# A change to a kernel

A Trainium2 kernel in raw Bass. Each change is traced through the code before it is run; then its result is given, and at the end why.

## The inputs

The reference program's inputs, by name, type and shape:

~~~text
x: float32 [32, 56, 256]
ctx_2048: float32 [32, 1500, 256]
mask_BxS2_bf1: bool [32, 1500]
mask_Bx1xSxS2_ff0: float32 [32, 1, 56, 1500]
L0_xattn_ln1_w: float32 [256]
L0_xattn_ln1_b: float32 [256]
L0_xattn_q_w: float32 [256, 256]
L0_xattn_q_b: float32 [256]
L0_xattn_k_w: float32 [256, 256]
L0_xattn_k_b: float32 [256]
L0_xattn_v_w: float32 [256, 256]
L0_xattn_v_b: float32 [256]
L0_xattn_cproj_w: float32 [256, 256]
L0_xattn_cproj_b: float32 [256]
L0_xattn_ln2_w: float32 [256]
L0_xattn_ln2_b: float32 [256]
L0_xattn_fc_w: float32 [256, 1024]
L0_xattn_fc_b: float32 [1024]
L0_xattn_proj_w: float32 [1024, 256]
L0_xattn_proj_b: float32 [256]
L1_xattn_Wq: float32 [256, 256]
L1_xattn_bq: float32 [256]
L1_xattn_Wk: float32 [256, 64]
L1_xattn_bk: float32 [64]
L1_xattn_Wv: float32 [256, 64]
L1_xattn_bv: float32 [64]
L1_xattn_Wo: float32 [256, 256]
L1_xattn_bo: float32 [256]
L1_xattn_gamma: float32 [256]
L1_xattn_beta: float32 [256]
~~~

## The kernel

This version passes the check below. Parts that the changes do not touch are left out, as marked.

~~~python
from contextlib import ExitStack
import numpy as np
import concourse.bass as bass
from concourse import mybir
F32 = mybir.dt.float32
BF16 = mybir.dt.bfloat16
U8 = mybir.dt.uint8
ALU = mybir.AluOpType
ACT = mybir.ActivationFunctionType
AX = mybir.AxisListType
B, LQ, D, LK = 32, 56, 256, 1500
TOK = B * LQ
KT = D // 128
KP = 128
NKT = -(-LK // KP)
LKP = NKT * KP
NCH, CH = 3, 500
HU = 8
COLS = HU * LQ
SLOTS = NKT
INNER = 4 * D
# ... lines 22 to 28 stand in the diff
CHUNK = 4 * SUB
NCHUNK = TOK // CHUNK
class Layer:
    def __init__(self, n, heads, kv_heads, eps):
        self.n, self.heads, self.kv, self.eps = n, heads, kv_heads, eps
        self.hd = D // heads
        self.ub = heads // HU
        self.upi = 2 * self.ub
        self.nu = B * self.ub
        self.hk = HU * kv_heads // heads
        self.m_row = 97 if n == 0 else 104
        self.kvd = kv_heads * self.hd
        self.second = 64 if n == 0 else LQ
        self.krows = min(128, self.kvd)
        self.scale = float(self.hd) ** -0.5
        if n == 0:
# ... lines 45 to 50 stand in the diff
L1 = Layer(1, 32, 8, 1e-6)
def wait(eng, sem, n, apart=False):
    if not isinstance(n, int):
        eng.wait_ge(sem, n)
        if apart:
            eng.nop(nofuse=True)
    elif n > 0:
# ... lines 58 to 68 stand in the diff
        def sb(name, shape, dt):
            return ctx.enter_context(nc.sbuf_tensor(P + name, shape, dt))
        def pb(name, shape, dt=F32):
            return ctx.enter_context(nc.psum_tensor(P + name, shape, dt))
        def sem(name):
            return ctx.enter_context(nc.semaphore(P + name))
        stack_k = [sb(f"stack_k{i}", [128, HK, LKP], BF16) for i in range(4)]
        stack_q = [sb(f"stack_q{i}", [128, HU, LQ], BF16) for i in range(4)]
        ctxt = [sb(f"ctxt{i}", [128, KT, LK], F32) for i in range(2)]
        k32 = [sb(f"k32_{i}", [128, 4 * KP if first else LK], F32) for i in range(2)]
        k_rest = sb("k_rest", [128, 4 * KP if first else LK], F32)
# ... lines 80 to 86 stand in the diff
        identb = sb("identb", [128, 128], BF16)
        pair_max = [sb(f"pair_max{i}", [128, 4, NCH], F32) for i in range(2)]
        row_max = sb("row_max", [128, 4], F32)
        max_rest = sb("max_rest", [128, 4], F32)
        neg_parts = [sb(f"neg_parts{i}", [128, 4, 3], BF16) for i in range(2)]
        neg_rows = [sb(f"neg_rows{i}", [3, HU, LQ], BF16) for i in range(2)]
        if not first:
            v_t = [sb(f"v_t{i}", [128, LKP], F32) for i in range(2)]
        if first:
            kmask_sb = [sb(f"kmask{i}", [128, LK], U8) for i in range(2)]
            bias_row = [sb(f"bias_row{i}", [1, LK], BF16) for i in range(2)]
        else:
            mask_f = sb("mask_f", [128, LK], F32)
            mask_rest = sb("mask_rest", [128, LK], F32)
            mask_p = [sb(f"mask_p{i}", [128, LK], BF16) for i in range(2)]
            mask_p2 = [sb(f"mask_p2_{i}", [128, LK], BF16) for i in range(2)]
            mask_01 = [sb(f"mask_01_{i}", [128, LK], F32) for i in range(2)]
            stack_m = [sb(f"stack_m{i}", [128, LKP], BF16) for i in range(2)]
# ... lines 105 to 107 left out
        pv = [pb(f"pv{i}", [128, 512]) for i in range(2)]
# ... lines 109 to 116 left out
        s_ot = [sem(f"o_t_stored{i}") for i in range(2)]
        s_scored = sem("exp_tile_scored")
        s_exp = sem("exp_done")
        s_pv = sem("probs_used")
        s_otc = sem("o_t_copied")
# ... lines 122 to 133 left out
        else:
            s_mf = sem("mask_loaded")
            s_ms = sem("mask_steps")
            s_m01 = sem("mask_01_done")
            s_m2 = sem("mask_p2_done")
            s_stm = sem("stack_m_loaded")
        def is_in(i, v, total=NU, per=UPI):
            return not isinstance(i, int) or 0 <= per * i + v < total
# ... lines 142 to 180 left out
        loads = [(w_sb[:, :, 0, :], wk.rearrange("(k p) n -> p k n", p=128)),
# ... lines 182 to 184 left out
        for s in range(4):
            loads.append((stack_k[s][128 - k_const.shape[0]:, :, 0:LK],
                          k_const.unsqueeze(1).to_broadcast([k_const.shape[0], HK, LK])))
            loads.append((stack_q[s][CR:, :, :], q_const.rearrange("p (h q) -> p h q", h=HU)))
        if not first:
            loads.append((i2[:], i2_d[:]))
        MEMSETS = 11 if first else 18
        KSTEPS = 4 * NCH
        def ready(eng):
            eng.wait_ge(s_const, 16 * len(loads))
# ... lines 195 to 197 left out
        def _(sp):
            for dst, src in loads:
                sp.dma_start(dst, src).then_inc(s_const, 16)
            ready(sp)
            def load_ctx(n, x):
                sp.dma_start(ctxt[x][:], ctx_t[n].rearrange("(k p) s -> p k s", p=128)).then_inc(s_ctx[x], 16)
                if first:
                    sp.dma_start(kmask_sb[x][:], kmask[n].rearrange("(o s) -> o s", o=1).to_broadcast([128, LK])
                                 ).then_inc(s_ctx[x], 16)
            load_ctx(0, 0)
# ... lines 208 to 225 stand in the diff
                        sp.dma_start(stack_q[w % 4][M:M + 3, :, :], neg_rows[w % 2][:]).then_inc(s_neg[w % 2], 16)
                    if is_in(i, v + 3):
                        w = v + 3
                        s = w % 4
                        wb = w // UB
                        wait(sp, s_scored, SLOTS * (UPI * i + w - 3), apart=True)
                        if first:
                            wait(sp, s_kstore[w % 2], 16 * (q(i, w, 2) + 1), apart=True)
                            wait(sp, s_bias, 2 * i + wb + 1, apart=True)
                            sp.dma_start(stack_k[s][96:97, :, 0:LK],
                                         bias_row[wb % 2][:].unsqueeze(1).to_broadcast([1, HK, LK])
                                         ).then_inc(s_stack[s], 16)
                            src_k = key_dram[w % 4]
                        else:
                            wait(sp, s_kstore[wb % 2], 16 * (i + wb // 2 + 1), apart=True)
                            wait(sp, s_m2, 2 * i + wb + 1, apart=True)
                            sp.dma_start(stack_k[s][CR:CR + LQ, :, 0:LK],
                                         mask_p2[wb % 2][0:LQ, :].unsqueeze(1).to_broadcast([LQ, HK, LK])
                                         ).then_inc(s_stack[s], 16)
                            src_k = key_dram[wb % 2, (w % UB) * HK * HD:(w % UB + 1) * HK * HD]
                        src_k = src_k.rearrange("(d h) p n -> d p h n", d=HD)
                        col = (2 * i + wb) * LQ
                        for r in range(6):
                            sp.dma_start(stack_k[s][r * HD:(r + 1) * HD, :, 0:LK],
                                         src_k[:, K_PART[r]]).then_inc(s_stack[s], 16)
                        sp.dma_start(stack_q[s][0:CR, :, :],
# ... lines 252 to 257 stand in the diff
                            wait(sp, s_vd, NKT * (n - 1), apart=True)
                        else:
                            wait(sp, s_kd, NCH * (n - 1), apart=True)
                            wait(sp, s_vt, NCH * (n - 1), apart=True)
                        load_ctx(n, (b + 1) % 2)
                    if first and is_in(i, v + 4):
                        w = v + 4
                        wait(sp, s_kp, KSTEPS * (UPI * i + w + 1), apart=True)
# ... lines 266 to 268 left out
            for p in range(2):
                sp.wait_ge(s_ot[p], 16 * (NU // 2))
        @block.gpsimd
        def _(pool):
            for x in range(2):
                nc.gpsimd.memset(v_sb[x][:], 1.0).then_inc(s_init, 1)
            for x in range(4):
                nc.gpsimd.memset(stack_k[x][:, :, LK:LKP], 0.0).then_inc(s_init, 1)
            if not first:
                for t in (mask_f, mask_01[0], mask_01[1]):
                    nc.gpsimd.memset(t[:], 0.0).then_inc(s_init, 1)
                for x in range(2):
                    nc.gpsimd.memset(stack_m[x][:], 0.0).then_inc(s_init, 1)
                    nc.gpsimd.memset(v_t[x][:, LK:LKP], 0.0).then_inc(s_init, 1)
            ready(pool)
            def split_keys(i, w, x, n, slot, free):
                rows = ly.krows
# ... lines 286 to 298 left out
            def body(i):
                for v in range(UPI):
# ... lines 301 to 304 left out
                    if first:
                        if v % UB == 0:
                            wait(pool, s_ctx[b % 2], 32 * (i + b // 2 + 2), apart=True)
                            wait(pool, s_stack[(v + 1) % 4], stack_count(i, v + 1), apart=True)
                            nc.gpsimd.tensor_scalar(bias_row[b % 2][:], kmask_sb[b % 2][0:1, :], -1.0, BIG,
                                                    ALU.add, ALU.mult).then_inc(s_bias, 1)
                    elif v % UB == 0:
                        wait(pool, s_mf, 32 * (n + 1), apart=True)
                        wait(pool, s_stm, 32 * n, apart=True)
                        wait(pool, s_ms, 4 * n, apart=True)
                        nc.gpsimd.tensor_scalar(mask_f[:], mask_f[:], -BIG, None, ALU.max).then_inc(s_ms, 1)
                        wait(pool, s_ms, 4 * n + 1, apart=True)
                        nc.gpsimd.tensor_copy(mask_p[0][:], mask_f[:]).then_inc(s_ms, 1)
                        wait(pool, s_ms, 4 * n + 2, apart=True)
                        nc.gpsimd.tensor_tensor(mask_rest[:], mask_f[:], mask_p[0][:], ALU.subtract).then_inc(s_ms, 1)
                        wait(pool, s_ms, 4 * n + 3, apart=True)
                        nc.gpsimd.tensor_copy(mask_p[1][:], mask_rest[:]).then_inc(s_ms, 1)
                    elif v % UB == 1:
                        wait(pool, s_ms, 4 * n + 4, apart=True)
                        wait(pool, s_stack[(v + 2) % 4], stack_count(i, v + 2), apart=True)
                        nc.gpsimd.tensor_tensor(mask_p2[b % 2][:], mask_rest[:], mask_p[1][:],
                                                ALU.subtract).then_inc(s_m2, 1)
                    elif v % UB == 2:
# ... lines 328 to 330 left out
                    else:
                        wait(pool, s_m2, n + 1, apart=True)
                        wait(pool, s_mxd, SLOTS * UB * (n - 1), apart=True)
                        nc.gpsimd.tensor_tensor(mask_01[b % 2][:], mask_f[:], mask_p2[b % 2][:],
                                                ALU.subtract).then_inc(s_m01, 1)
            iterations(pool, body)
        @block.scalar
        def _(act):
            def drain_o(i, v):
                p = v % 2
# ... lines 341 to 350 stand in the diff
                if kind == "V":
                    nc.scalar.copy(v_sb[(b + 1) % 2][0:keys_in(n), n, :, 0:HD],
                                   pj[0:keys_in(n), 0:ly.kvd].rearrange("p (h d) -> p h d", d=HD)).then_inc(s_vd, 1)
                elif kind == "T":
                    nc.scalar.copy(v_sb[(b + 1) % 2][0:KP, 4 * n:4 * n + 4, :, 0:HD],
                                   pj[0:KP, 0:4 * ly.kvd].rearrange("p (t h d) -> p t h d", h=ly.kv, d=HD)).then_inc(s_vd, 1)
                else:
                    nc.scalar.copy(v_t[b % 2][64:128, chunk(n)], pj[64:128, 0:chunk_len(n)]).then_inc(s_vt, 1)
            def body(i):
                k = 0
                for v in range(UPI):
                    for slot in range(SLOTS):
                        if is_in(i, v):
                            t = SLOTS * (UPI * i + v) + slot
                            act.wait_ge(s_scored, t + 1)
                            wait(act, s_pv, t + 1 - NPR)
                            n = SLOTS * v + slot
                            nc.scalar.activation(probs[n % NPR][0:KP, :], ex[n % 2][0:KP, 0:COLS],
                                                 ACT.Exp).then_inc(s_exp, 1)
                        if slot == 2 and is_in(i, v) and is_in(i, v - 1):
# ... lines 371 to 376 left out
            drain_o(NI - 1, UPI - 1)
        @block.vector
        def _(dve):
            for x in range(2):
                nc.vector.memset(pv[x][:], 0.0).then_inc(s_init, 1)
# ... lines 382 to 384 left out
            nc.vector.tensor_copy(identb[:], ident[:]).then_inc(s_identb, 1)
            def bank_event(i, v, kind, n, k):
                b = v // UB
                wait(dve, s_pjf, pj_base(i) + k + 1)
                if kind == "K":
                    if first:
# ... lines 391 to 395 left out
                        nc.vector.scalar_tensor_tensor(
                            out=key, in0=pj[:, 0:chunk_len(n)], scalar=bk_sb[:, w % UB:w % UB + 1],
                            in1=kmask_sb[b % 2][:, chunk(n)], op0=ALU.add, op1=ALU.mult).then_inc(s_kd, 1)
                        wait(dve, s_kd, NCH * (UPI * i + w) + n + 1)
# ... lines 400 to 412 left out
                else:
                    wait(dve, s_neg[(v + 1) % 2], 16 * q(i, v + 1, 2))
                    nc.vector.tensor_copy(
                        neg_rows[(v + 1) % 2][:].rearrange("p (a h) q -> p a h q", h=2),
                        pj[0:3, :].rearrange("p (a c) -> p a c", a=4)[:, :, 0:2 * ly.second].rearrange(
                            "p a (h q) -> p a h q", h=2)[:, :, :, 0:LQ]).then_inc(s_ng, 1)
            def body(i):
                k = 0
                for v in range(UPI):
                    for slot in range(SLOTS):
                        if is_in(i, v + 2):
# ... lines 424 to 426 left out
                            bank = mx[(SLOTS * w + slot) % NMX]
                            dst = pair_max[w % 2][:, pair, c:c + 1]
                            wait(dve, s_mxs, t + 1, apart=not first)
                            if first:
                                nc.vector.tensor_reduce(dst, bank[:, 0:CH], AX.X, ALU.max).then_inc(s_mxd, 1)
                            else:
                                wb = w // UB
                                if slot == 0 and w % UB == 0:
                                    wait(dve, s_m01, 2 * i + wb + 1, apart=True)
# ... lines 436 to 443 left out
                    if is_in(i, v + 2):
# ... lines 445 to 447 left out
                        wait(dve, s_mxd, SLOTS * (UPI * i + w + 1))
                        nc.vector.tensor_reduce(row_max[:], pair_max[w % 2][:], AX.X, ALU.max).then_inc(s_rm, 1)
                        wait(dve, s_rm, g + 1)
                        wait(dve, s_ng, UPI * i + w - 1)
                        nc.vector.tensor_scalar(parts[:, :, 0], row_max[:], -1.0, None, ALU.mult).then_inc(s_rm, 1)
                        wait(dve, s_rm, g + 2)
                        nc.vector.scalar_tensor_tensor(out=max_rest[:], in0=row_max[:], scalar=-1.0, in1=parts[:, :, 0],
                                                       op0=ALU.mult, op1=ALU.subtract).then_inc(s_rm, 1)
# ... lines 456 to 462 left out
        def _(pe):
            ready(pe)
            pe.wait_ge(s_identb, 1)
            def exp_scores(i, v, slot):
                s, b = v % 4, v // UB
                k = SLOTS * v + slot
                bank = ex[k % 2]
                keys = slice(slot * KP, (slot + 1) * KP)
                if slot == 0:
                    wait(pe, s_neg[v % 2], 16 * (q(i, v, 2) + 1))
                    if not first and v % UB == 0:
                        wait(pe, s_stm, 32 * (2 * i + b + 1))
                wait(pe, s_exp, SLOTS * (UPI * i + v) + slot - 1)
                if first:
                    for h in range(HU):
                        mm = nc.tensor.matmul(bank[0:KP, h * LQ:(h + 1) * LQ], stack_k[s][:, h, keys],
                                              stack_q[s][:, h, :], start=True, stop=True, skip_group_check=True)
                else:
                    nc.tensor.matmul(bank[0:KP, 0:COLS], stack_m[b % 2][:, keys], i2[:], start=True, stop=False,
                                     skip_group_check=True)
                    for g in range(HK):
                        n = HU // HK
                        mm = nc.tensor.matmul(bank[0:KP, g * n * LQ:(g + 1) * n * LQ], stack_k[s][:, g, keys],
                                              stack_q[s][:, g * n:(g + 1) * n, :], start=False, stop=True,
                                              skip_group_check=True)
                mm.then_inc(s_scored, 1)
            def max_scores(i, w, slot):
# ... lines 490 to 493 left out
                wait(pe, s_mxd, SLOTS * (UPI * i + w) + slot + 1 - NMX)
                bank = mx[(SLOTS * w + slot) % NMX]
                keys = slice(c * CH, (c + 1) * CH)
                if first:
                    for h in range(2):
                        head = 2 * pair + h
                        mm = nc.tensor.matmul(bank[64 * h:64 * h + LQ, 0:CH], stack_q[s][:, head, :],
                                              stack_k[s][:, head, keys], start=True, stop=True,
                                              skip_group_check=True)
                else:
                    mm = nc.tensor.matmul(bank[0:2 * LQ, 0:CH], stack_q[s][:, 2 * pair:2 * pair + 2, :],
                                          stack_k[s][:, pair // 2, keys], start=True, stop=True)
                mm.then_inc(s_mxs, 1)
            def use_probs(i, v, slot):
                b = v // UB
                k = SLOTS * v + slot
                p = probs[k % NPR]
                bank = pv[v % 2]
                pe.wait_ge(s_exp, SLOTS * (UPI * i + v) + slot + 1)
                if slot == 0:
                    wait(pe, s_otc, UPI * i + v - 1)
# ... lines 515 to 529 stand in the diff
                    v, kind, n = all_events(i)[k - 1]
                elif isinstance(i, int) and i < 0:
                    return
                else:
                    v, kind, n = all_events(i - 1 if isinstance(i, int) else i)[-1]
                    v -= UPI
                b = v // UB
                if kind in "VT":
                    wait(pe, s_vd, ly.v_copies * (2 * i + b + 1) + n + 1)
                elif kind == "K":
                    if not first:
                        wait(pe, s_vt, NCH * (2 * i + b + 2) + n + 1)
                    wait(pe, s_kd, NCH * (UPI * i + v + 4 if first else 2 * i + b + 2) + n + 1)
                else:
                    wait(pe, s_ng, UPI * i + v + 2)
            def bank_event(i, v, kind, n, k):
                b = v // UB
                proj_free(i, k)
                if kind == "V":
                    for kt in range(KT):
                        mm = nc.tensor.matmul(pj[0:keys_in(n), 0:ly.kvd],
                                              ctxt[(b + 1) % 2][:, kt, n * KP:n * KP + keys_in(n)],
                                              w_sb[:, kt, 1, :], start=(kt == 0), stop=(kt == KT - 1))
                    mm.then_inc(s_pjf, 1)
                elif kind == "K":
                    if n == 0 and (not first or v % UB == 0):
                        pe.wait_ge(s_ctx[b % 2], (32 if first else 16) * (i + b // 2 + 2))
                    m = (v % UB) * 128 if first else 0
                    for kt in range(KT):
                        mm = nc.tensor.matmul(pj[:, 0:chunk_len(n)],
                                              w_sb[:, kt].rearrange("p a n -> p (a n)")[:, m:m + 128],
                                              ctxt[b % 2][:, kt, chunk(n)],
                                              start=(kt == 0), stop=(kt == KT - 1))
                    mm.then_inc(s_pjf, 1)
                elif kind == "T":
                    wait(pe, s_vt, NCH * (2 * i + b + 1) + n + 1, apart=True)
                    for t in range(4):
                        at = (4 * n + t) * KP
                        mm = nc.tensor.transpose(pj[0:KP, t * ly.kvd:(t + 1) * ly.kvd],
                                                 v_t[(b + 1) % 2][64:128, at:at + KP], ident[64:128, 64:128])
                    mm.then_inc(s_pjf, 1)
                else:
                    wait(pe, s_np, UPI * i + v + 2)
                    for pair in range(4):
                        mm = nc.tensor.matmul(pj[0:3, pair * 128:(pair + 1) * 128], neg_parts[(v + 1) % 2][:, pair, :],
                                              identb[:], start=True, stop=True, skip_group_check=True)
                    mm.then_inc(s_pjf, 1)
            def body(i):
                k = 0
                for v in range(UPI):
                    for slot in range(SLOTS):
                        if is_in(i, v):
# ... lines 582 to 596 stand in the diff
    def begin(self, i):
        self.i, self.n = i, 0
    def link(self, ins, apart=False):
        ins.then_inc(self.sem, 1)
        self.n += 1
        wait(self.eng, self.sem, self.i * self.per + self.n, apart)
    def end(self):
        assert self.n == self.per, self.n
def row(v, n):
    return v.rearrange("(o n) -> o n", o=1).to_broadcast([128, n])
def row_stats(nc, link, x, eps, stats, aggr, inv_var):
    for s in range(4):
        link(nc.vector.bn_stats(stats[0:SUB, s, :], x[0:SUB, s, :]), apart=True)
        link(nc.vector.bn_aggr(aggr[0:SUB, s, :], stats[0:SUB, s, :]))
    link(nc.vector.tensor_scalar(inv_var[0:SUB, :], aggr[0:SUB, :, 1], eps, None, ALU.add))
    link(nc.vector.reciprocal(inv_var[0:SUB, :], inv_var[0:SUB, :]))
def normalize(nc, link, out, x, aggr, rstd):
    for s in range(4):
        link(nc.vector.tensor_scalar(out[0:SUB, s, :], x[0:SUB, s, :], aggr[0:SUB, s, 0:1], rstd[0:SUB, s:s + 1],
                                     ALU.subtract, ALU.mult))
def transpose_rows(nc, banks, x, ident):
    for kt in range(KT):
        for s in range(4):
            mm = nc.tensor.transpose(banks[kt][:, s * SUB:(s + 1) * SUB], x[0:SUB, s, kt * 128:(kt + 1) * 128],
                                     ident[0:SUB, 0:SUB])
    return mm
def project_queries(nc, banks, w, x_t):
    for m in range(2):
        for kt in range(KT):
            mm = nc.tensor.matmul(banks[m][:, 0:CHUNK], w[:, kt, m * 128:(m + 1) * 128], x_t[:, kt, :],
# ... lines 627 to 635 left out
def store_queries(sp, ly, q_stack, parts, i, s_out):
    rows = HU * ly.hd
    tiles = q_stack.rearrange("(m e) c h t -> e m c h t", e=128 // rows)
    for r in range(6):
        for e in range(128 // rows):
            dst = tiles[e, :, r * ly.hd:(r + 1) * ly.hd, :, bass.ds(i * CHUNK, CHUNK)]
            sp.dma_start(dst.rearrange("m d h t -> (d h) m t"),
                         parts[e * rows:(e + 1) * rows, Q_PART[r], :, :]).then_inc(s_out, 16)
def first_queries(nc, x, ln_w, ln_b, wq, bq, ident_d, q_stack):
    with ExitStack() as ctx:
        def sb(name, shape, dt=F32):
            return ctx.enter_context(nc.sbuf_tensor("q_" + name, shape, dt))
        def sem(name):
            return ctx.enter_context(nc.semaphore("q_" + name))
# ... lines 650 to 654 left out
        w, lw, lb, b, ident = (sb("w", [128, KT, D]), sb("lw", [128, 2]), sb("lb", [128, 2]), sb("b", [128, 2]),
                               sb("ident", [128, 128]))
# ... lines 657 to 661 left out
        s_xn, s_tp, s_xt, s_qp, s_q, s_dve = (sem("x_normed"), sem("x_transposed"), sem("x_t_done"),
                                              sem("queries_projected"), sem("queries_split"), sem("dve_steps"))
        loads = [(w[:], wq.rearrange("(k p) n -> p k n", p=128)), (lw[:], ln_w[:]), (lb[:], ln_b[:]),
# ... lines 665 to 667 left out
        def _(sp):
            for dst, src in loads:
                sp.dma_start(dst, src).then_inc(s_w, 16)
            with sp.Fori(0, NCHUNK) as i:
                sp.dma_start(x_sb[0:SUB], x[bass.ds(i * CHUNK, CHUNK), :].rearrange("(s p) d -> p s d", p=SUB)).then_inc(s_x, 16)
# ... lines 673 to 681 left out
        def _(dve):
            chain = Chain(dve, s_dve, 22)
            dve.wait_ge(s_w, 16 * len(loads))
            with dve.Fori(0, NCHUNK) as i:
# ... lines 686 to 692 left out
                dve.wait_ge(s_tp, i + 1)
# ... lines 694 to 703 left out
        def _(pe):
            pe.wait_ge(s_w, 16 * len(loads))
            with pe.Fori(0, NCHUNK) as i:
                pe.wait_ge(s_xn, i + 1)
                transpose_rows(nc, t_banks, xn, ident).then_inc(s_tp, 1)
                pe.wait_ge(s_xt, i + 1)
                project_queries(nc, q_banks, w, x_t).then_inc(s_qp, 1)
def middle(nc, x, o_t, bv, wc, bc, ln_w, ln_b, wf, bf, wp, bp, wq1, bq1, ident_d, hidden_d, q_stack):
    H, HD = L0.heads, L0.hd
    G = H // 4
    MF = INNER // 128
    with ExitStack() as ctx:
        def sb(name, shape, dt=F32):
            return ctx.enter_context(nc.sbuf_tensor("m_" + name, shape, dt))
        def sem(name):
            return ctx.enter_context(nc.semaphore("m_" + name))
        x_sb = sb("x", [128, 4, D])
        ot_sb = sb("ot", [128, G, CHUNK])
        inv = sb("inv", [128, 4, H])
        bv_sb = sb("bv", [128, KT])
        o_sb = sb("o", [128, 4, D])
# ... lines 725 to 733 left out
        lw, lb, bf_sb, bq_sb, ident = (sb("lw", [128, 2]), sb("lb", [128, 2]), sb("bf", [128, MF]), sb("bq", [128, 2]),
                                       sb("ident", [128, 128]))
        q32, rest = sb("q32", [128, 2, CHUNK]), sb("rest", [128, 2, CHUNK])
        parts = sb("parts", [128, 3, 2, CHUNK], BF16)
        bank = [ctx.enter_context(nc.psum_tensor(f"m_b{i}", [128, 512], F32)) for i in range(8)]
        s_w, s_in, s_out = sem("weights_loaded"), sem("inputs_loaded"), sem("outputs_stored")
        s_pe = sem("pe_stages")
        s_on, s_ot, s_yn, s_yt, s_x1, s_x1t, s_q, s_dve = (
# ... lines 742 to 744 left out
        loads = [(wc_sb[:], wc.rearrange("(k p) n -> p k n", p=128)), (wf_sb[:], wf.rearrange("(k p) n -> p k n", p=128)),
# ... lines 746 to 750 left out
        def _(sp):
            for dst, src in loads:
                sp.dma_start(dst, src).then_inc(s_w, 16)
            with sp.Fori(0, NCHUNK) as i:
                sp.dma_start(ot_sb[:], o_t[:, :, bass.ds(i * CHUNK, CHUNK)]).then_inc(s_in, 16)
                sp.dma_start(x_sb[0:SUB], x[bass.ds(i * CHUNK, CHUNK), :].rearrange("(s p) d -> p s d", p=SUB)).then_inc(s_in, 16)
# ... lines 757 to 763 left out
        def _(act):
            act.wait_ge(s_w, 16 * len(loads))
# ... lines 766 to 773 left out
        def _(dve):
            chain = Chain(dve, s_dve, 50)
            dve.wait_ge(s_w, 16 * len(loads))
            with dve.Fori(0, NCHUNK) as i:
# ... lines 778 to 786 left out
                dve.sem_inc(s_on, 1)
# ... lines 788 to 793 left out
                dve.sem_inc(s_ot, 1)
# ... lines 795 to 825 left out
        def _(pe):
            pe.wait_ge(s_w, 16 * len(loads))
            with pe.Fori(0, NCHUNK) as i:
                pe.wait_ge(s_in, 32 * i + 32)
                for s in range(4):
                    for g in range(G):
                        mm = nc.tensor.transpose(bank[s][0:SUB, g * 128:(g + 1) * 128],
                                                 ot_sb[:, g, s * SUB:(s + 1) * SUB], ident[:])
                mm.then_inc(s_pe, 1)
                pe.wait_ge(s_on, i + 1)
                transpose_rows(nc, bank[4:6], o_sb, ident).then_inc(s_pe, 1)
                pe.wait_ge(s_ot, i + 1)
                for s in range(4):
                    for kt in range(KT):
                        mm = nc.tensor.matmul(bank[6 + s // 2][0:SUB, (s % 2) * D:(s % 2 + 1) * D],
                                              t_sb[:, kt, s * SUB:(s + 1) * SUB], wc_sb[:, kt, :],
                                              start=(kt == 0), stop=(kt == KT - 1))
                mm.then_inc(s_pe, 1)
                pe.wait_ge(s_yn, i + 1)
                transpose_rows(nc, bank[4:6], yn, ident).then_inc(s_pe, 1)
                pe.wait_ge(s_yt, i + 1)
                for m in range(MF):
                    if m >= 4:
                        pe.wait_ge(s_gelu, i * MF + m - 3)
                    for kt in range(KT):
                        mm = nc.tensor.matmul(bank[m % 4][:, 0:CHUNK], wf_sb[:, kt, m * 128:(m + 1) * 128],
                                              t_sb[:, kt, :], start=(kt == 0), stop=(kt == KT - 1))
                    mm.then_inc(s_fc, 1)
                pe.wait_ge(s_gelu, i * MF + MF)
                for s in range(4):
                    for m in range(MF):
                        mm = nc.tensor.matmul(bank[6 + s // 2][0:SUB, (s % 2) * D:(s % 2 + 1) * D],
                                              act_t[:, m, s * SUB:(s + 1) * SUB], wp_sb[:, m, :],
                                              start=(m == 0), stop=(m == MF - 1))
                mm.then_inc(s_pe, 1)
                pe.wait_ge(s_x1, i + 1)
# ... lines 862 to 870 stand in the diff
        def sem(name):
            return ctx.enter_context(nc.semaphore("l_" + name))
        x_sb = sb("x", [128, 4, D])
        ot_sb = sb("ot", [128, G, CHUNK])
        inv = sb("inv", [128, 4, H])
        bv_sb = sb("bv", [128, KT])
        o_sb = sb("o", [128, 4, D])
        t_sb = sb("t", [128, KT, CHUNK])
        hid, yn = sb("hid", [128, 4, D]), sb("yn", [128, 4, D])
        stats, aggr = sb("stats", [128, 4, 6]), sb("aggr", [128, 4, 2])
        inv_var, rstd = sb("inv_var", [128, 4]), sb("rstd", [128, 4])
        s_var, s_rstd = sem("variances_done"), sem("rstd_done")
        wo_sb, bo_sb, ga_sb, be_sb, ident = (sb("wo", [128, KT, D]), sb("bo", [128, D]), sb("ga", [128, D]),
                                             sb("be", [128, D]), sb("ident", [128, 128]))
        bank = [ctx.enter_context(nc.psum_tensor(f"l_b{i}", [128, 512], F32)) for i in range(8)]
        s_w, s_in, s_out = sem("weights_loaded"), sem("inputs_loaded"), sem("outputs_stored")
# ... lines 887 to 893 stand in the diff
        def _(sp):
            for dst, src in loads:
                sp.dma_start(dst, src).then_inc(s_w, 16)
            with sp.Fori(0, NCHUNK) as i:
                sp.dma_start(ot_sb[:], o_t[:, :, bass.ds(i * CHUNK, CHUNK)]).then_inc(s_in, 16)
                sp.dma_start(x_sb[0:SUB], hidden_d[bass.ds(i * CHUNK, CHUNK), :].rearrange("(s p) d -> p s d", p=SUB)).then_inc(s_in, 16)
                wait(sp, s_y, i + 1, apart=True)
                sp.dma_start(out_d[bass.ds(i * CHUNK, CHUNK), :].rearrange("(s p) d -> p s d", p=SUB),
                             yn[0:SUB]).then_inc(s_out, 16)
            sp.wait_ge(s_out, 16 * NCHUNK)
        @block.scalar
        def _(act):
            with act.Fori(0, NCHUNK) as i:
                act.wait_ge(s_var, i + 1)
# ... lines 908 to 928 stand in the diff
                    chain.link(nc.vector.tensor_scalar(t_sb[:, kt, :], bank[4 + kt][:, 0:CHUNK], bv_sb[:, kt:kt + 1],
                                                       None, ALU.add))
                dve.sem_inc(s_ot, 1)
                for s in range(4):
                    chain.link(nc.vector.tensor_tensor(x_sb[0:SUB, s, :], x_sb[0:SUB, s, :], bo_sb[0:SUB, :], ALU.add))
                dve.wait_ge(s_pe, 2 * i + 2)
                for s in range(4):
                    src = bank[6 + s // 2][0:SUB, (s % 2) * D:(s % 2 + 1) * D]
                    chain.link(nc.vector.tensor_tensor(hid[0:SUB, s, :], src, x_sb[0:SUB, s, :], ALU.add))
                row_stats(nc, chain.link, hid, L1.eps, stats, aggr, inv_var)
                dve.sem_inc(s_var, 1)
                dve.wait_ge(s_rstd, i + 1)
                normalize(nc, chain.link, yn, hid, aggr, rstd)
                for s in range(4):
                    chain.link(nc.vector.tensor_tensor(yn[0:SUB, s, :], yn[0:SUB, s, :], ga_sb[0:SUB, :], ALU.mult))
                for s in range(4):
                    chain.link(nc.vector.tensor_tensor(yn[0:SUB, s, :], yn[0:SUB, s, :], be_sb[0:SUB, :], ALU.add))
                dve.sem_inc(s_y, 1)
                dve.wait_ge(s_out, 16 * i + 16)
                chain.end()
        @block.tensor
        def _(pe):
            pe.wait_ge(s_w, 16 * len(loads))
# ... lines 952 to 962 stand in the diff
                pe.wait_ge(s_ot, i + 1)
                for s in range(4):
                    for kt in range(KT):
                        mm = nc.tensor.matmul(bank[6 + s // 2][0:SUB, (s % 2) * D:(s % 2 + 1) * D],
                                              t_sb[:, kt, s * SUB:(s + 1) * SUB], wo_sb[:, kt, :],
                                              start=(kt == 0), stop=(kt == KT - 1))
                mm.then_inc(s_pe, 1)
def build(nc, a, out):
    def scratch(name, shape, dt=F32):
        return nc.dram_tensor(name, shape, dt, kind="Internal").ap()
# ... lines 973 to 979 stand in the diff
    attention(nc, L0, q0, a["ctx_t"], a["kmask"], None, a[w0 + "k_w"], a[w0 + "k_b"], a[w0 + "v_w"],
              a["k_const0"], a["q_const0"], a["i2"], a["ident"], keys0, o_t0)
    middle(nc, a["x"], o_t0, a[w0 + "v_b"], a[w0 + "cproj_w"], a[w0 + "cproj_b"], a[w0 + "ln2_w"], a[w0 + "ln2_b"], a[w0 + "fc_w"],
# ... lines 983 to 989 stand in the diff
    v = v.reshape(v.shape[:-1] + (units, heads, hd))
    return np.ascontiguousarray(np.swapaxes(v, -1, -2).reshape(v.shape[:-3] + (-1,)))
def layouts(inputs, bf16):
    a = {n: np.ascontiguousarray(v) for n, v in inputs.items() if n.startswith("L")}
    for ly, q_names, k_names in ((L0, ("L0_xattn_q_w", "L0_xattn_q_b"), ("L0_xattn_k_w", "L0_xattn_k_b")),
                                 (L1, ("L1_xattn_Wq", "L1_xattn_bq"), ("L1_xattn_Wk", "L1_xattn_bk"))):
        for n in q_names:
            a[n] = by_unit(a[n], ly.ub, HU, ly.hd)
        for n in k_names:
            a[n] = by_unit(a[n], ly.ub, ly.hk, ly.hd)
    for n in COLUMNS:
# ... lines 1001 to 1013 stand in the diff
    k1 = np.zeros((24, LK))
    k1[0:3] = 1
    q0 = np.zeros((32, COLS))
    q0[0] = 1
    q1 = np.zeros((80, COLS))
    q1[0:LQ] = eye
    i2 = np.zeros((128, COLS))
    i2[0:LQ] = eye
    i2[LQ:2 * LQ] = eye
# ... lines 1023 to 1025 left out
def kernel(**inputs):
# ... lines 1027 to 1029 left out
    arrays = layouts(inputs, mybir.dt.np(BF16))
    args = {n: nc.dram_tensor("in_" + n, v.shape, mybir.dt.from_np(v.dtype), kind="ExternalInput").ap()
            for n, v in arrays.items()}
    out = nc.dram_tensor("out_0", (TOK, D), F32, kind="ExternalOutput").ap()
# ... lines 1034 to 1036 left out
~~~

## The check

Each version is built for the chip and then run in the instruction-level simulator with its race detector on. The run must end, and the outputs must be finite and agree with the reference within bounds. A version can fail by a data race, a semaphore race, a deadlock, NaN or inf, wrong values, a read of memory that it has not written, or a refusal by the build. The simulator fills memory that was never written with NaN and refuses most reads of bytes that still belong to an earlier tile.

## Change 1, to the kernel above

~~~diff
--- before.py
+++ after.py
@@ -22,7 +22,6 @@
 BIG = float(2.0 ** 126)
 K_PART = (0, 0, 0, 1, 1, 2)
 Q_PART = (0, 1, 2, 0, 1, 0)
-NPR = 3
 NMX = 3
 STACK_DMAS = 9
 SUB = 2 * LQ
@@ -45,6 +44,7 @@
             self.events = {0: "V", 1: "V", 2: "V", 3: "m", 4: "V", 5: "V", 6: "K", 7: "V", 8: "K", 10: "K"}
         else:
             self.events = {3: "m", 5: "T", 8: "K"}
+        self.npr = 3 if n == 0 else 4
         self.vt = NKT // self.ub
         self.v_copies = NKT if n == 0 else NCH
 L0 = Layer(0, 16, 16, 1e-5)
@@ -58,11 +58,12 @@
         eng.wait_ge(sem, n)
 def attention(nc, ly, q_stack, ctx_t, kmask, amask, wk, bk, wv, k_const, q_const, i2_d, ident_d, key_dram, o_t):
     P = f"a{ly.n}_"
-    UB, UPI, NU, HD, HK = ly.ub, ly.upi, ly.nu, ly.hd, ly.hk
+    UB, UPI, NU, HD, HK, NPR = ly.ub, ly.upi, ly.nu, ly.hd, ly.hk, ly.npr
     NI = B // 2
     M = ly.m_row
     CR = 6 * HD
     VW = HD + 1
+    OG = 2 if ly.n == 0 else 4
     VROW = ly.kv * VW
     first = ly.n == 0
     with ExitStack() as ctx:
@@ -80,7 +81,7 @@
         k_parts = [sb(f"k_parts{i}", [128, 3, LK], BF16) for i in range(2)]
         v_sb = [sb(f"v_sb{i}", [128, NKT, ly.kv, VW], F32) for i in range(2)]
         probs = [sb(f"probs{i}", [128, COLS], F32) for i in range(NPR)]
-        ot_sb = [sb(f"ot_sb{i}", [128, 2, LQ], F32) for i in range(2)]
+        ot_sb = [sb(f"ot_sb{i}", [128, OG, LQ], F32) for i in range(2)]
         w_sb = sb("w_sb", [128, KT, 2, ly.kvd], F32)
         bk_sb = sb("bk_sb", [128, 2], F32)
         ident = sb("ident", [128, 128], F32)
@@ -208,18 +209,6 @@
             def body(i):
                 for v in range(UPI):
                     b = v // UB
-                    if not first and v % UB == 0 and is_in(i, b + 2, B, 2):
-                        n = 2 * i + b + 2
-                        wait(sp, s_m01, n, apart=True)
-                        for h in range(2):
-                            sp.dma_start(mask_f[h * LQ:(h + 1) * LQ, :], amask[n]).then_inc(s_mf, 16)
-                    if not first and v % UB == 0 and is_in(i, b + 1, B, 2):
-                        n = 2 * i + b + 1
-                        wait(sp, s_m2, n + 1, apart=True)
-                        wait(sp, s_scored, SLOTS * UB * (n - 1), apart=True)
-                        for h in range(2):
-                            sp.dma_start(stack_m[(b + 1) % 2][h * LQ:(h + 1) * LQ, 0:LK],
-                                         mask_p[h][h * LQ:(h + 1) * LQ, :]).then_inc(s_stm, 16)
                     if is_in(i, v + 1):
                         w = v + 1
                         wait(sp, s_ng, UPI * i + w + 1, apart=True)
@@ -252,6 +241,18 @@
                                      q_stack[w % UB, :, :, bass.ds(col, LQ)]).then_inc(s_stack[s], 16)
                         sp.dma_start(stack_q[s][M:M + 3, :, :],
                                      q_const[q_const.shape[0] - 3:, :].rearrange("p (h q) -> p h q", h=HU)).then_inc(s_stack[s], 16)
+                    if not first and v % UB == 0 and is_in(i, b + 2, B, 2):
+                        n = 2 * i + b + 2
+                        wait(sp, s_m01, n, apart=True)
+                        for h in range(2):
+                            sp.dma_start(mask_f[h * LQ:(h + 1) * LQ, :], amask[n]).then_inc(s_mf, 16)
+                    if not first and v % UB == 0 and is_in(i, b + 1, B, 2):
+                        n = 2 * i + b + 1
+                        wait(sp, s_m2, n + 1, apart=True)
+                        wait(sp, s_scored, SLOTS * UB * (n - 1), apart=True)
+                        for h in range(2):
+                            sp.dma_start(stack_m[(b + 1) % 2][h * LQ:(h + 1) * LQ, 0:LK],
+                                         mask_p[h][h * LQ:(h + 1) * LQ, :]).then_inc(s_stm, 16)
                     if v % UB == UB - 1 and is_in(i, b + 3, B, 2):
                         n = 2 * i + b + 3
                         if first:
@@ -341,10 +342,10 @@
                 b = v // UB
                 wait(act, s_pv, SLOTS * (UPI * i + v + 1))
                 wait(act, s_ot[p], 16 * q(i, v, 2))
-                nc.scalar.copy(ot_sb[p][:], pv[p][:, 0:2 * LQ].rearrange("p (g q) -> p g q", g=2)).then_inc(s_otc, 1)
+                nc.scalar.copy(ot_sb[p][:], pv[p][:, 0:OG * LQ].rearrange("p (g q) -> p g q", g=OG)).then_inc(s_otc, 1)
                 wait(act, s_otc, UPI * i + v + 1)
-                g = 2 * (v % UB)
-                act.dma_start(o_t[:, g:g + 2, bass.ds((2 * i + b) * LQ, LQ)], ot_sb[p][:]).then_inc(s_ot[p], 16)
+                g = OG * (v % UB)
+                act.dma_start(o_t[:, g:g + OG, bass.ds((2 * i + b) * LQ, LQ)], ot_sb[p][:]).then_inc(s_ot[p], 16)
             def bank_event(i, v, kind, n, k):
                 b = v // UB
                 wait(act, s_pjf, pj_base(i) + k + 1)
@@ -515,15 +516,22 @@
                     if v % UB == 0:
                         wait(pe, s_vd, ly.v_copies * (2 * i + b + 1))
                 rows = keys_in(slot)
-                n = 1 if first else 2
-                for g in range(HU // 4 // n):
-                    for j in range(4):
-                        head = (v % UB) * HU + 4 * g + j if first else 2 * (v % UB) + j // 2
-                        at = (4 * g + j) * n * LQ
-                        mm = nc.tensor.matmul(bank[32 * j:32 * j + VW, g * n * LQ:(g + 1) * n * LQ],
-                                              v_sb[b % 2][0:rows, slot, head, :], p[0:rows, at:at + n * LQ],
-                                              start=(slot == 0 and g == 0), stop=(slot == SLOTS - 1),
-                                              skip_group_check=True)
+                if first:
+                    for g in range(2):
+                        for j in range(4):
+                            head = 4 * g + j
+                            mm = nc.tensor.matmul(bank[32 * j:32 * j + VW, g * LQ:(g + 1) * LQ],
+                                                  v_sb[b % 2][0:rows, slot, (v % UB) * HU + head, :],
+                                                  p[0:rows, head * LQ:(head + 1) * LQ],
+                                                  start=(slot == 0 and g == 0), stop=(slot == SLOTS - 1),
+                                                  skip_group_check=True)
+                else:
+                    for g in range(2):
+                        j = 2 * (slot % 2) + g
+                        mm = nc.tensor.matmul(bank[32 * j:32 * j + VW, 0:4 * LQ],
+                                              v_sb[b % 2][0:rows, slot, 2 * (v % UB) + g, :],
+                                              p[0:rows, g * 4 * LQ:(g + 1) * 4 * LQ],
+                                              start=(slot < 2), stop=(slot >= SLOTS - 2), skip_group_check=True)
                 mm.then_inc(s_pv, 1)
             def proj_free(i, k):
                 if k > 0:
@@ -582,15 +590,17 @@
                             exp_scores(i, v, slot)
                         if is_in(i, v + 2):
                             max_scores(i, v + 2, slot)
-                        if slot > 0 and is_in(i, v):
-                            use_probs(i, v, slot - 1)
-                        if slot == 0 and is_in(i, v - 1):
-                            use_probs(i, v - 1, SLOTS - 1)
+                        for back in ((1,) if first else (2, 1) if slot % 2 == 0 else ()):
+                            if slot > 0 and is_in(i, v):
+                                use_probs(i, v, slot - back)
+                            if slot == 0 and is_in(i, v - 1):
+                                use_probs(i, v - 1, SLOTS - back)
                         for kind, n in pj_events(i, v, slot):
                             bank_event(i, v, kind, n, k)
                             k += 1
             iterations(pe, body)
-            use_probs(NI - 1, UPI - 1, SLOTS - 1)
+            for back in ((1,) if first else (2, 1)):
+                use_probs(NI - 1, UPI - 1, SLOTS - back)
 class Chain:
     def __init__(self, eng, sem, per):
         self.eng, self.sem, self.per, self.n, self.i = eng, sem, per, 0, 0
@@ -862,9 +872,10 @@
                 transpose_rows(nc, bank[4:6], out, ident).then_inc(s_pe, 1)
                 pe.wait_ge(s_x1t, i + 1)
                 project_queries(nc, bank[0:2], wq_sb, t_sb).then_inc(s_qp, 1)
-def last(nc, hidden_d, o_t, bv, wo, bo, gamma, beta, ident_d, out_d):
+def last(nc, hidden_d, o_t, bv, wo, bo, gamma, beta, ident_d, fold_d, out_d):
     H, HD = L1.heads, L1.hd
-    G = H // 4
+    G = H // 2
+    VW = HD + 1
     with ExitStack() as ctx:
         def sb(name, shape, dt=F32):
             return ctx.enter_context(nc.sbuf_tensor("l_" + name, shape, dt))
@@ -887,7 +898,9 @@
         s_tp, s_pe, s_on, s_ot, s_y, s_dve = (
             sem("sums_transposed"), sem("pe_stages"), sem("o_normed"), sem("o_t_done"),
             sem("output_done"), sem("dve_steps"))
-        loads = [(bv_sb[:], bv[:]), (wo_sb[:], wo.rearrange("(k p) n -> p k n", p=128)), (bo_sb[:], row(bo, D)), (ga_sb[:], row(gamma, D)),
+        fold = sb("fold", [128, 2 * VW])
+        loads = [(bv_sb[:], bv[:]), (wo_sb[:], wo.rearrange("(k p) n -> p k n", p=128)), (bo_sb[:], row(bo, D)),
+                 (ga_sb[:], row(gamma, D)), (fold[:], fold_d[:]),
                  (be_sb[:], row(beta, D)), (ident[:], ident_d[:])]
         block = ctx.enter_context(nc.Block())
         @block.sync
@@ -908,21 +921,18 @@
                 nc.scalar.activation(rstd[0:SUB, :], inv_var[0:SUB, :], ACT.Sqrt).then_inc(s_rstd, 1)
         @block.vector
         def _(dve):
-            chain = Chain(dve, s_dve, 56)
+            chain = Chain(dve, s_dve, 40)
             dve.wait_ge(s_w, 16 * len(loads))
             with dve.Fori(0, NCHUNK) as i:
                 chain.begin(i)
                 dve.wait_ge(s_in, 32 * i + 32)
                 for s in range(4):
                     dve.wait_ge(s_tp, 4 * i + s + 1)
-                    for half in range(2):
-                        o = bank[(2 * s) % 4 + half][0:SUB, :].rearrange("p (u r j c) -> p u r j c", u=2, r=2, j=4)
-                        iv = inv[0:SUB, s, 16 * half:16 * half + 16].rearrange("p (u j r) -> p u r j", u=2, r=2)
-                        chain.link(nc.vector.reciprocal(iv, o[:, :, :, :, HD]))
-                        ov = o_sb[0:SUB, s, 128 * half:128 * half + 128].rearrange("p (u j r d) -> p u r j d", u=2, r=2, j=4)
-                        for u in range(2):
-                            chain.link(nc.vector.tensor_tensor(ov[:, u], o[:, u, :, :, 0:HD],
-                                                               iv[:, u].unsqueeze(3).to_broadcast([SUB, 2, 4, HD]), ALU.mult))
+                    o = bank[s][0:SUB, 0:H * VW].rearrange("p (h c) -> p h c", c=VW)
+                    chain.link(nc.vector.reciprocal(inv[0:SUB, s, :], o[:, :, HD]))
+                    chain.link(nc.vector.tensor_tensor(
+                        o_sb[0:SUB, s, :].rearrange("p (h d) -> p h d", d=HD), o[:, :, 0:HD],
+                        inv[0:SUB, s, :].unsqueeze(2).to_broadcast([SUB, H, HD]), ALU.mult))
                     dve.sem_inc(s_on, 1)
                 dve.wait_ge(s_pe, 2 * i + 1)
                 for kt in range(KT):
@@ -952,11 +962,10 @@
             with pe.Fori(0, NCHUNK) as i:
                 pe.wait_ge(s_in, 32 * i + 32)
                 for s in range(4):
-                    if s >= 2:
-                        pe.wait_ge(s_on, 4 * i + s - 1)
                     for g in range(G):
-                        mm = nc.tensor.transpose(bank[(2 * s) % 4 + g // 4][0:SUB, (g % 4) * 128:(g % 4 + 1) * 128],
-                                                 ot_sb[:, g, s * SUB:(s + 1) * SUB], ident[:])
+                        mm = nc.tensor.matmul(bank[s][0:SUB, g * 2 * VW:(g + 1) * 2 * VW],
+                                              ot_sb[:, g, s * SUB:(s + 1) * SUB], fold[:], start=True, stop=True,
+                                              skip_group_check=True)
                     mm.then_inc(s_tp, 1)
                 pe.wait_ge(s_on, 4 * i + 4)
                 transpose_rows(nc, bank[4:6], o_sb, ident).then_inc(s_pe, 1)
@@ -973,7 +982,7 @@
     q0, q1 = (scratch(f"q_stack{ly.n}", [ly.ub, 6 * ly.hd, HU, TOK], BF16) for ly in (L0, L1))
     keys0 = scratch("key_parts0", [4, 128, 3, LK], BF16)
     keys1 = scratch("key_parts1", [2, L1.kvd, 3, LK], BF16)
-    o_t0, o_t1 = scratch("o_t0", [128, L0.heads // 4, TOK]), scratch("o_t1", [128, L1.heads // 4, TOK])
+    o_t0, o_t1 = scratch("o_t0", [128, L0.heads // 4, TOK]), scratch("o_t1", [128, L1.heads // 2, TOK])
     hidden = scratch("hidden", [TOK, D])
     w0, w1 = "L0_xattn_", "L1_xattn_"
     first_queries(nc, a["x"], a[w0 + "ln1_w"], a[w0 + "ln1_b"], a[w0 + "q_w"], a[w0 + "q_b"], a["ident"], q0)
@@ -983,7 +992,7 @@
            a[w0 + "fc_b"], a[w0 + "proj_w"], a[w0 + "proj_b"], a[w1 + "Wq"], a[w1 + "bq"], a["ident"], hidden, q1)
     attention(nc, L1, q1, a["ctx_t"], None, a["amask"], a[w1 + "Wk"], a[w1 + "bk"], a[w1 + "Wv"],
               a["k_const1"], a["q_const1"], a["i2"], a["ident"], keys1, o_t1)
-    last(nc, hidden, o_t1, a["bv_heads1"], a[w1 + "Wo"], a[w1 + "bo"], a[w1 + "gamma"], a[w1 + "beta"], a["ident"], out)
+    last(nc, hidden, o_t1, a["bv_heads1"], a[w1 + "Wo"], a[w1 + "bo"], a[w1 + "gamma"], a[w1 + "beta"], a["ident"], a["fold"], out)
 COLUMNS = ["L0_xattn_" + n for n in ("ln1_w", "ln1_b", "q_b", "k_b", "v_b", "ln2_w", "ln2_b", "fc_b")] + [
     "L1_xattn_bq", "L1_xattn_bk"]
 def by_unit(v, units, heads, hd):
@@ -1001,13 +1010,21 @@
         v = a[n].reshape(-1)
         a[n] = np.ascontiguousarray(v.reshape(-1, min(128, v.size)).T)
     bv = np.ascontiguousarray(inputs["L1_xattn_bv"]).reshape(L1.kv, 1, L1.hd)
-    a["bv_heads1"] = np.ascontiguousarray(
-        np.broadcast_to(bv, (L1.kv, L1.heads // L1.kv, L1.hd)).reshape(KT, 128).T)
+    bv = np.broadcast_to(bv, (L1.kv, L1.heads // L1.kv, L1.hd))
+    heads = (L1.ub, 2, L1.heads // L1.kv)
+    a["bv_heads1"] = np.ascontiguousarray(bv.reshape(heads + (L1.hd,)).swapaxes(1, 2).reshape(KT, 128).T)
+    wo = a["L1_xattn_Wo"]
+    a["L1_xattn_Wo"] = np.ascontiguousarray(wo.reshape(heads + (L1.hd, D)).swapaxes(1, 2).reshape(D, D))
     a["x"] = np.ascontiguousarray(inputs["x"]).reshape(TOK, D)
     a["ctx_t"] = np.ascontiguousarray(np.asarray(inputs["ctx_2048"]).transpose(0, 2, 1))
     a["kmask"] = np.ascontiguousarray(inputs["mask_BxS2_bf1"]).view(np.uint8)
     a["amask"] = np.ascontiguousarray(inputs["mask_Bx1xSxS2_ff0"]).reshape(B, LQ, LK)
     a["ident"] = np.eye(128, dtype=np.float32)
+    width = L1.hd + 1
+    fold = np.zeros((4, 32, 2, width), np.float32)
+    for j in range(4):
+        fold[j, 0:width, j % 2] = np.eye(width)
+    a["fold"] = fold.reshape(128, 2 * width)
     eye = np.tile(np.eye(LQ), (1, HU))
     k0 = np.zeros((32, LK))
     k0[1:4] = 1
~~~

### Trace

1. Hunks in order.
- Global `NPR = 3` goes; `self.npr` is 3 for L0 and 4 for L1, and is unpacked in `attention`.
- `OG` (2 or 4) widens `ot_sb`, the drain copy and the store to `o_t`.
- In SP's body the `mask_f` and `stack_m` loads move from before the `v + 1` and `v + 3` blocks to after them (semaphores `s_mf`, `s_stm`).
- `use_probs`: L0 is rewritten with the same indices; L1 issues two matmuls per slot, and the quadrant depends on slot parity.
- PE's body: L1 calls `use_probs` in pairs at even slots; so does the tail.
- `last`: `G = 16`, a `fold` load, fold matmuls in place of transposes, DVE chain 40 instead of 56, and the `s >= 2` wait removed.
- Host: `o_t1` is wider; `bv_heads1` and `Wo` are permuted; `fold` is added.

2. Constants for L1: heads 32, kv 8, hd 8, `ub` 4, `upi` 8, `hk` 2, `VW` 9, SLOTS 12, COLS 448, SUB 112, CHUNK 448.

3. Does L0 still compute the same thing? Old `at = (4 * g + j) * LQ`; new `head * LQ` with `head = 4 * g + j`. V head, columns and `start=(slot == 0 and g == 0)` match. `back` is only 1, and `OG` is 2. L0 is unchanged.

4. L1 accumulation in `pv`. Slot 0 writes quadrants j=0,1; slot 1 writes j=2,3; slot 2 writes 0,1 again. `start=(slot < 2)` gives each quadrant one starting matmul over columns 0:224. Can slot 1's start erase slot 0's bits? The Trainium skill's PSUM page says that the clear covers the bank times the quadrants written; j=2,3 are other quadrants, so slot 0's sums survive and slots 2 to 11 add. Output partitions start at 0, 32, 64, 96 and end at 105 at most.

5. Operands: lhsT `v_sb[..., 2 * (v % UB) + g, :]` is [rows, 9], and rhs `p[0:rows, g*224:(g+1)*224]` covers heads 4g..4g+3, which share kv head 2u+g. Slot 11 has rows 92 on both sides. The denominators, from column 8 of ones, accumulate separately by parity.

6. Partitions 32j+9 to 32j+31 are copied too. Are they written? `nc.vector.memset(pv[x][:], 0.0)` covers the bank, and a matmul leaves inactive partitions' data alone. They stay zero, so `ot_sb` is finite on all 128 rows.

7. Pairing against `probs`. PE at slot 2 uses 0,1; at slot 4 uses 2,3; at slot 0 of the next unit uses 10,11. ACT at tick t waits `s_pv >= t + 1 - 4`: t=4 needs 1, t=5 needs 2, t=6 needs 3 (met at slot 4). PE at slot 4 first needs `s_exp >= 3`, then 3 and 4; exp 3 needs no `s_pv`. At an odd slot s, PE has used s-1 tiles, while ACT's exp s asks for s-3. No cycle arises. The buffer for t is that of t-4, whose use is the one counted, so the overwrite is ordered.

8. Negative index: `use_probs(i, -1, 10)` has k=-2, and -2 % 4 = 2; the true value 94 % 4 = 2. `pv[-1 % 2]` is 1, `v_sb[-1 % 2]` is 1, and unit -1 % 4 is 3. All agree. Wait value `96*i - 12 + 11` equals tile 10's. The tail adds slots 10 and 11 of the last unit, after which `drain_o(NI - 1, UPI - 1)` sees its full count.

9. Drain and V reuse. ACT drains unit v-1 at slot 2 and waits `SLOTS * (...)`; PE reaches that count at slot 0 of v, needing only exp 11 of v-1. Slot 0 of v now runs at slot 2 and waits `s_otc` for unit v-2, drained by ACT in the previous unit. Could the T copy overwrite `v_sb` still being read? T is listed at slot 5, behind ACT's slot-2 drain; its exact unit placement is left out. The last reader still runs at slot 0, so the paired use moves no final read later.

10. SP move: can the mask loads now wait on something needing them? At v=4b, first comes `s_ng >= UPI*i + v + 2`, supplied by the `m` event in unit v. Then the stack of unit v+3 waits `s_scored >= 12*v`, `s_kstore` for block b, and `s_m2 >= b+1`. None concerns block b+1's `stack_m` or b+2's `mask_f`. `stack_m[b+1]` is first read at unit v+4, and `mask_01` of block b+1 is asked for by DVE at v+2 but comes from the `mask_f` loaded one block earlier. The `s_scored` threshold of `stack_m`, 48*(n-1), equals 12*v as well. Pool's wait at `v % UB == 1` on `s_stack[(v + 2) % 4]` names a load issued in the same SP visit, now before the masks. Pool's definitions of b and n are left out; their printed waits fit block b+2.

11. The start, taking the negative trip that `is_in` and `i < 0` indicate: at i=-1, v=0 loads `mask_f` 0; at v=4, `mask_f` 1 after `s_m01 >= 1` and `stack_m` 0. Neither `v + 1` nor `v + 3` is in range at those visits, so nothing new precedes them. At i=0, v=0, neg of unit 1 and stack of unit 3 come first, needing neither mask 2 nor `stack_m` 1. Each moved block carries its own waits, so the WAR protection of `mask_f` and `stack_m` moves with it.

12. `o_t1`: [128, 16, TOK]; g=4u, columns c=0..3, so plane 4u+c holds head 8u+4r+c in quadrants r and r+2. Store shapes [128,4,56] match. All units fill all 16 planes.

13. Fold: `fold[j, 0:9, j % 2] = eye(9)` reshapes to [128,18]. Matmul gives [112,18] per g: both parities summed, at column g*18 + r*9 + c'. 16*18 = 288 columns fit one bank. Every matmul has start=True on disjoint columns and nothing accumulates; clearing bits keeps data.

14. Head order after fold is (u, c, r). `heads = (4, 2, 4)` with `swapaxes(1, 2)` turns (u, r, c) into (u, c, r) for both `bv` and the rows of `Wo`. They correspond to `o_sb`'s columns.

15. DVE in `last`: reciprocal on [112,32], then a multiply on [112,32,8] with one PSUM input. Links: 24 become 8, and 56 - 24 + 8 = 40, as declared. `bank[0..3]` are distinct, so the removed wait protected a reuse that no longer exists; the next trip is held by `pe.wait_ge(s_on, 4 * i + 4)`, and each `s_on` increment follows a linked wait. Banks 4 to 7 are untouched by the fold.

16. `fold` is allocated before `loads`, loaded under `s_w` with `len(loads)`, passed by name, and is fp32. `ot_sb` in `last` grows to 28672 bytes per partition and L1 attention grows by 2688; the printed L1 buffers come to about 170 KB, far from 208 KiB.

17. Weighing: no fault followed from any step. The riskiest new access is slot 1's starting matmul in the same bank as slot 0's open group; `j = 2 * (slot % 2) + g` closes it by separating quadrants. The remaining doubt is the hidden Pool and event lines beside the SP reorder. The forecast is a pass.

Verdict before the run: it passes the check (chance of passing: 88 in 100).

### Result

The version passed the check.

## Why change 1 passed

A near version read memory that it had not written, or went out of bounds:

~~~text
RuntimeError: Attempt to read data for psum tensor l_b0 (id: 29) accessed memory that's potentially conflicting with
  - a1_mx0 (line 73, 
~~~

From that version to this one:

~~~diff
--- before.py
+++ after.py
@@ -928,4 +928,5 @@
                 dve.wait_ge(s_in, 32 * i + 32)
                 for s in range(4):
+                    dve.wait_ge(s_tp, 4 * i + s + 1)
                     o = bank[s][0:SUB, 0:H * VW].rearrange("p (h c) -> p h c", c=VW)
                     chain.link(nc.vector.reciprocal(inv[0:SUB, s, :], o[:, :, HD]))
~~~

The easiest place to break is the handoff of the fold result from PE to DVE in `last`. PE writes `bank[s][0:SUB, g * 2 * VW:(g + 1) * 2 * VW]` for all 16 values of `g`, and only then `mm.then_inc(s_tp, 1)` fires. DVE reads `o[:, :, HD]` of the same bank. In this version `dve.wait_ge(s_tp, 4 * i + s + 1)` precedes that read: trip 0 needs 1, 2, 3, 4 for `s` 0 to 3, trip 1 needs 5 to 8. Matmuls complete in program order (Trainium skill, TensorE page), so the last one's increment covers all 16.

The near version differs by that line alone. There DVE had only `dve.wait_ge(s_in, 32 * i + 32)`, the same threshold PE starts on, so DVE could read `l_b0` while its bytes still belonged to `a1_mx0`. The message names exactly these two tensors; that the reader is the reciprocal, the first DVE use of `bank[s]`, is likely.

The opposite direction holds as well. With `bank[s]` distinct for four `s`, no reuse occurs inside a trip, and `pe.wait_ge(s_on, 4 * i + 4)` keeps the next trip's writes behind the reads. The rule is the checker's, and the message shows it here: most reads of bytes that still belong to an earlier tensor are refused.

The trace in hindsight. The forecast was right. Steps 13 and 15 decided the handoff's layout and reuse: 16*18 = 288 columns in one bank, and 56 - 24 + 8 = 40 links, which the printed links confirm (8 + 32). Step 15 closed the write-after-read side, but no step quoted the `s_tp` wait, so the read-after-write that the near version broke was never closed; the pass was reached without its main guard.

Step 16 is false in "about 170 KB": the printed L1 attention buffers add up to 162232 bytes per partition. Its 28672 and 2688 are right.

Steps 9, 10 and 11 leaned on left-out lines, for event placement, Pool's `b` and `n`, and the negative trip; the result settles that doubt for the simulator. A chip run is not run.

To carry over. When a change rewrites both the PSUM producer and its reader on another engine and drops a bank-reuse wait, check both directions: the reader's wait on the producer's semaphore before its first read, and the producer's wait before it writes those banks again.
